# A change to a kernel

A Trainium2 kernel in Tile. Each change is traced through the code before it is run; then its result is given, and at the end why.

## The inputs

From the reference program:

~~~python
kernel_name = 'mk_cond_resid_d4_seqx_r4_9c0c0f'
~~~

The reference program's inputs, by name, type and shape:

~~~text
x: float32 [32, 64, 512]
itok_B_1_198: int32 [32]
itok_B_0_3: int32 [32]
itok_B_0_6: int32 [32]
itok_Bx257_0_4111: int32 [32, 257]
itok_B_37_3939: int32 [32]
L0_cond_weights: float32 [200, 64, 64]
L1_cond_W_base: float32 [512, 512]
L1_cond_Wt: float32 [512, 512]
L1_cond_A: float32 [4, 16, 512]
L1_cond_B_w: float32 [4, 512, 16]
L1_cond_Wp: float32 [512, 512]
L1_cond_scaling: float32 [4]
L2_cond_W: float32 [512, 512]
L2_cond_A: float32 [8, 16, 512]
L2_cond_Bm: float32 [8, 512, 16]
L2_cond_scalings: float32 [8]
L3_cond_Wq: float32 [512, 512]
L3_cond_Wk: float32 [256, 512]
L3_cond_Wv: float32 [256, 512]
L3_cond_Wo: float32 [512, 512]
L3_cond_q_norm_scale: float32 [64]
L3_cond_k_norm_scale: float32 [64]
L3_cond_k_blocks: float32 [4112, 4, 16, 64]
L3_cond_v_blocks: float32 [4112, 4, 16, 64]
~~~

## The kernel

This version passes the check below. Parts that the changes do not touch are left out, as marked.

~~~python
from contextlib import ExitStack
import concourse.bass as bass
import concourse.tile as tile
from concourse import mybir
from concourse._compat import with_exitstack
from concourse.masks import make_identity
F32 = mybir.dt.float32
I32 = mybir.dt.int32
AF = mybir.ActivationFunctionType
ALU = mybir.AluOpType
AX = mybir.AxisListType
PSUM = bass.MemoryType.PSUM
DRAM = bass.MemoryType.DRAM
B, T, D = 32, 64, 512
P = 128
NT = B * T // P
NC = D // P
H, G, HD = 8, 4, 64
BLOCK, NBLK, WINDOW = 16, 257, 256
WBLK = 21
WPOS = WBLK * BLOCK
KC = WPOS // 3
ENT = 5
E1, R1, E2, R2 = 4, 16, 8, 16
KV1, KVB = 3, 8
SCALE = 256.0**-0.5
EPS = 1e-6
# ... lines 28 to 33 left out
def cond_resid_kernel(
# ... lines 35 to 53 left out
    wqT: bass.AP,
    wkvT: bass.AP,
    woT: bass.AP,
    qns: bass.AP,
    kns: bass.AP,
    cache: bass.AP,
    invf: bass.AP,
    out: bass.AP,
):
    nc = tc.nc
    ctx.enter_context(
# ... lines 65 to 69 left out
    first.enter_context(
        tc.manual_schedule(engines={mybir.EngineType.DVE, mybir.EngineType.Activation})
    )
    const = ctx.enter_context(tc.tile_pool(name="const", bufs=1))
    wts = ctx.enter_context(tc.tile_pool(name="wts", bufs=1))
    keep = ctx.enter_context(tc.tile_pool(name="keep", bufs=1))
    dram = ctx.enter_context(tc.tile_pool(name="dram", bufs=1, space=DRAM))
    phase = ExitStack()
    lin = phase.enter_context(tc.tile_pool(name="lin", bufs=1))
# ... lines 79 to 84 stand in the diff
    def bank(name):
# ... lines 86 to 92 stand in the diff
    w0g = [lin.tile([P, PER, HD], F32, name=f"w0g{n}") for n in range(NG)]
    wds = [lin.tile([P, PER, P], F32, name=f"wd{n}") for n in range(2)]
    wq_s = wts.tile([P, NC, D], F32, name="wq_s")
    wkv_s = wts.tile([P, NC, D], F32, tag="kvo", name="wkv_s")
    prep_stack = ExitStack()
    prep = prep_stack.enter_context(tc.tile_pool(name="prep", bufs=1))
    NF = HD // 2
    ang = prep.tile([P, NT, NF], F32, name="ang")
    turns = prep.tile([P, NT * NF], F32, name="turns")
    red = prep.tile([P, NT * NF], F32, name="red")
    wbT_s = prep.tile([P, NC, D], F32, name="wbT_s")
    wb_s = prep.tile([P, NC, D], F32, name="wb_s")
    w2_s = prep.tile([P, NC, D], F32, name="w2_s")
    a2_s = prep.tile([P, NC, P], F32, name="a2_s")
    a1_s = prep.tile([P, NC, 2, N1], F32, name="a1_s")
    wt_s = prep.tile([P, NC, D], F32, name="wt_s")
# ... lines 109 to 115 stand in the diff
    def load_x(i):
        x0s[i] = xs.tile([P, D], F32, tag="x0", name=f"x0_{i}", bufs=6)
        nc.sync.dma_start(x0s[i], x[i * P : (i + 1) * P, :])
    part_i = const.tile([P, 1], I32, name="part_i")
    nc.gpsimd.iota(part_i, [[0, 1]], base=0, channel_multiplier=1)
    def part(op, by, name):
        ti = const.tile([P, 1], I32, name=name + "_i")
        nc.vector.tensor_scalar(ti, part_i, by, None, op0=op)
        tf = const.tile([P, 1], F32, name=name)
        nc.vector.tensor_copy(tf, ti)
        return tf
    t_p = part(ALU.bitwise_and, T - 1, "t_p")
# ... lines 128 to 144 stand in the diff
    adapters = []
    for name, idx, scal, ne in (("m_l1", idx1, scal1, E1), ("m_l2", idx2, scal2, E2)):
        ii = prep.tile([P, B], I32, name=name + "_i")
        nc.sync.dma_start(ii, idx.partition_broadcast(P))
        sb = prep.tile([P, ne], F32, name=name + "_s")
        nc.sync.dma_start(sb, scal.partition_broadcast(P))
        adapters.append((name, ne, ii, sb))
    for i in range(4):
        load_x(i)
    ident = const.tile([P, P], F32, name="ident")
    make_identity(nc, ident)
    for wd in wds:
# ... lines 157 to 166 stand in the diff
    def product_T(f, w, name):
        pt = bank(name)
# ... lines 169 to 179 stand in the diff
    for ic in range(NC):
        for k in range(NC):
            nc.tensor.transpose(
                turned_w[k][:, ic * P : (ic + 1) * P], wbT_s[:, ic, k * P : (k + 1) * P], ident
            )
    for k in range(NC):
# ... lines 186 to 197 stand in the diff
    for h in range(2):
        rows = slice(h * T, (h + 1) * T)
        mine = cond_f.rearrange("p (i h) -> p h i", h=2)[rows, h, :]
        nc.vector.tensor_scalar(
            wrow[rows, :], mine, float(T), t_p[rows, :], op0=ALU.mult, op1=ALU.add
        )
    def gather_w0(j):
        for n in range(PER):
            i = j * PER + n
            nc.gpsimd.indirect_dma_start(
                out=w0g[j][:, n, :],
                out_offset=None,
# ... lines 210 to 245 stand in the diff
        nc.vector.tensor_scalar(p1, p1, 4, None, op0=ALU.arith_shift_right)
        ws = const.tile([n, ki.shape[1]], F32, name=name + "_ws")
        nc.vector.tensor_scalar(ws, p1, -float(BLOCK), 0.0, op0=ALU.add, op1=ALU.max)
        nc.vector.tensor_scalar(ws, ws, float(NBLK - WBLK), None, op0=ALU.min)
        s0i = const.tile([n, ki.shape[1]], I32, name=name + "_s0i")
        nc.vector.tensor_scalar(s0i, ki, 4, None, op0=ALU.arith_shift_right)
# ... lines 252 to 272 stand in the diff
            want[:, w : w + 1],
            tab_f,
            op0=ALU.is_equal,
# ... lines 276 to 281 stand in the diff
    b_sel = {}
    m2T = prep.tile([P, D], F32, name="m2T")
    c12T = prep.tile([P, P], F32, name="c12T")
# ... lines 285 to 292 stand in the diff
                lhsT=wb_s[:, k, ic * P : (ic + 1) * P],
                rhs=w2_s[:, k, :],
                start=k == 0,
                stop=k == NC - 1,
# ... lines 297 to 302 stand in the diff
            for k in range(NC):
                nc.tensor.matmul(
                    pt[:, ic * n : (ic + 1) * n],
                    lhsT=w[:, k, ic * P : (ic + 1) * P],
                    rhs=f[:, k, :],
                    start=k == 0,
# ... lines 309 to 342 stand in the diff
    nc.vector.tensor_scalar(
        at_i, part_i, 4, E1 - 1, op0=ALU.logical_shift_right, op1=ALU.bitwise_and
    )
    e1_p = const.tile([P, 1], F32, name="e1_p")
    nc.vector.tensor_copy(e1_p, at_i)
    masks, index_f = [], []
    for (name, ne, ii, sb), ep in zip(adapters, (e1_p, e_p)):
        fi = prep.tile([P, B], F32, name=name + "_f")
        nc.vector.tensor_copy(fi, ii)
        index_f.append(fi)
        sx = prep.tile([P, ne], F32, name=name + "_x")
        sp = prep.tile([P, 1], F32, name=name + "_p")
        nc.vector.scalar_tensor_tensor(
# ... lines 356 to 359 left out
            op0=ALU.is_equal,
            op1=ALU.mult,
            accum_out=sp,
        )
        m = prep.tile([P, B], F32, name=name)
        nc.vector.tensor_scalar(m, fi, ep, sp, op0=ALU.is_equal, op1=ALU.mult)
        masks.append(m)
    pick1 = prep.tile([P, B, R1], F32, name="pick1")
    pick2 = prep.tile([P, B, R1], F32, name="pick2")
    for pick, m, n in ((pick2, masks[1], P), (pick1, masks[0], N1)):
        nc.vector.tensor_tensor(
            pick[:n],
            m[:n, :].unsqueeze(2).to_broadcast([n, B, R1]),
# ... lines 373 to 414 stand in the diff
        pos.unsqueeze(2).to_broadcast([P, NT, NF]),
        iv.unsqueeze(1).to_broadcast([P, NT, NF]),
        op=ALU.mult,
    )
    angf = ang.rearrange("p i f -> p (i f)")
    def turns_of(quarter):
        nc.vector.tensor_scalar(turns, angf, 1.0 / TWO_PI, quarter, op0=ALU.mult, op1=ALU.add)
        nc.vector.tensor_scalar(turns, turns, ROUND, None, op0=ALU.add)
        nc.vector.tensor_scalar(turns, turns, -ROUND, None, op0=ALU.add)
    def within_half(quarter):
        last = angf
        for part_of in (PI_1, PI_2, PI_3):
            nc.vector.scalar_tensor_tensor(
                red, turns, -part_of, last, op0=ALU.mult, op1=ALU.add
            )
            last = red
# ... lines 431 to 462 stand in the diff
        for c in chunks:
            nc.tensor.matmul(
                picked[c, 1],
                lhsT=m2T[:, c * P : (c + 1) * P],
                rhs=pick2.rearrange("p b r -> p (b r)"),
# ... lines 468 to 470 left out
        for c in chunks:
            for n in range(2):
                rows = slice(n * N1, (n + 1) * N1)
                nc.tensor.matmul(
                    picked[c, n],
                    lhsT=m1T[rows, c * P : (c + 1) * P],
                    rhs=pick1[rows].rearrange("p b r -> p (b r)"),
                    start=n == 0,
                    stop=True,
                )
# ... lines 481 to 486 stand in the diff
    )
    l_p = const.tile([P, 1], F32, name="l_p")
    nc.vector.tensor_copy(l_p, l_i)
    mine_e = const.tile([P, B], F32, name="mine_e")
    nc.vector.tensor_scalar(index_f[1], index_f[1], float(E1), None, op0=ALU.add)
    nc.vector.tensor_tensor(mine_e, index_f[1], index_f[0], op=ALU.subtract)
    nc.vector.scalar_tensor_tensor(
        mine_e, mine_e, l_p, index_f[0], op0=ALU.mult, op1=ALU.add
    )
    brow = const.tile([P, SETS], I32, name="brow")
    for q in range(Q):
        rows = slice(q * 2 * R1, (q + 1) * 2 * R1)
        nc.vector.tensor_scalar(
            brow[rows, :],
            mine_e.rearrange("p (s q) -> p q s", q=Q)[rows, q, :],
            float(R1),
            off_p[rows, :],
            op0=ALU.mult,
            op1=ALU.add,
        )
    own = const.tile([P, Q], F32, name="own")
    nc.vector.tensor_scalar(own, io_e[:, :Q], q_p, None, op0=ALU.is_equal)
    zs = {}
    def gather_ranked(j):
        b_sel[j] = xs.tile([P, 2, D], F32, tag="b_sel", name=f"b_sel_{j}")
        for n in range(2 * j, 2 * j + 2):
            nc.gpsimd.indirect_dma_start(
                out=b_sel[j][:, n % 2, :],
                out_offset=None,
                in_=ranked,
                in_offset=bass.IndirectOffsetOnAxis(ap=brow[:, n : n + 1], axis=0),
            )
    HT = GT // 2
# ... lines 520 to 541 stand in the diff
        zs[j] = z
    def layers12(j):
        into = x3p.tile([P, NC, GT], F32, name=f"x3T_{j}")
        pls = [bank(f"x3_{j}_{o}") for o in range(NC)]
        for o, pl in enumerate(pls):
            for c in range(NC):
                nc.tensor.matmul(
                    pl,
                    lhsT=mm_s[:, c, o * P : (o + 1) * P],
                    rhs=xTs[j][:, c, :],
# ... lines 552 to 554 left out
        for o, pl in enumerate(pls):
            for n in range(2):
                to = slice(n * HT, (n + 1) * HT)
                nc.tensor.matmul(
                    pl[:, to],
                    lhsT=b_sel[j][:, n, o * P : (o + 1) * P],
                    rhs=zs[j][:, to],
# ... lines 562 to 564 left out
            nc.scalar.copy(into[:, o, :], pl)
        xTs[j] = into
    for i in range(6, 10):
        load_x(i)
    layer0(1)
# ... lines 570 to 576 stand in the diff
    for n, (src, factor) in enumerate(((qns, -SCALE), (kns, 1.0))):
        g = prep.tile([P, HD], F32, name=f"g{n}")
        nc.sync.dma_start(g, src.partition_broadcast(P))
        nc.vector.tensor_scalar(g, g, 1.0, factor * HD**0.5, op0=ALU.add, op1=ALU.mult)
# ... lines 581 to 586 stand in the diff
    nc.vector.tensor_scalar(ent_t, ent_t, off_p[:KC, :], None, op0=ALU.add)
    lim = const.tile([KC, B], F32, name="lim")
    nc.vector.tensor_scalar(
        lim, kv_f[:KC, :], -1.0, float(NBLK * BLOCK), op0=ALU.mult, op1=ALU.add
    )
    nc.vector.tensor_scalar(lim, lim, float(T), None, op0=ALU.min)
    ent_ok = prep.tile([KC, B, ENT], F32, name="ent_ok")
    nc.vector.tensor_tensor(
        ent_ok, ent_t, lim.unsqueeze(2).to_broadcast([KC, B, ENT]), op=ALU.is_lt
    )
    tf = ent_t.rearrange("p b j -> p (b j)")
    of = ent_ok.rearrange("p b j -> p (b j)")
    nc.vector.scalar_tensor_tensor(of, tf, 0.0, of, op0=ALU.is_ge, op1=ALU.mult)
# ... lines 600 to 612 stand in the diff
    work_stack = ExitStack()
    work = far_side(work_stack, "work", 2)
    NOWN = 3 * B // NT
    def find_owners(i):
        m = work.tile([KC, NOWN, B * ENT], F32, tag="m", name=f"m_{i}", bufs=1)
        for n in range(NOWN):
            at = i * NOWN + n
            nc.vector.scalar_tensor_tensor(
                m[:, n, :],
                ent_blk,
                blk[:, at : at + 1],
                ent_tok,
                op0=ALU.is_equal,
                op1=ALU.mult,
            )
        nc.vector.tensor_reduce(owner[:, i * NOWN : (i + 1) * NOWN], m, axis=AX.X, op=ALU.max)
    tabs = {}
    def tables(j):
        for n in (1, 0):
            for i in range(j * PER, (j + 1) * PER):
                tabs[i, n] = qw.tile([P, 2, 2, NF], F32, tag=f"t{n}", name=f"t{n}_{i}", bufs=8)
                nc.vector.tensor_tensor(
                    tabs[i, n],
                    gains[:, n],
                    trig[:, :, i, :].unsqueeze(2).to_broadcast([P, 2, 2, NF]),
# ... lines 638 to 644 stand in the diff
        for part_of in turning(*args):
            part_of()
    def turning(pool, src, nh, tab, dst, name):
        a = dst.rearrange("p (h d) -> p h d", d=HD)
        s3 = src.rearrange("p (h d) -> p h d", d=HD)
        r = pool.tile([P, nh, HD], F32, tag=f"rb{nh}", name=name, bufs=1)
        def cosines():
            nc.vector.tensor_tensor(
                a,
                s3,
                tab[:, 0].rearrange("p s f -> p (s f)").unsqueeze(1).to_broadcast([P, nh, HD]),
                op=ALU.mult,
            )
        def sines():
            for s in range(2):
                to = slice(s * NF, (s + 1) * NF)
                of = slice((1 - s) * NF, (2 - s) * NF)
                nc.vector.tensor_tensor(
                    r[:, :, to],
                    s3[:, :, of],
                    tab[:, 1, s, :].unsqueeze(1).to_broadcast([P, nh, NF]),
                    op=ALU.mult,
                )
        def both_of():
            nc.vector.tensor_tensor(a, a, r, op=ALU.add)
        return cosines, sines, both_of
# ... lines 671 to 682 left out
    def keys_values(i, ssum):
# ... lines 684 to 691 left out
        nc.scalar.copy(nk[:, GW:], pkv[:, GW:])
        turned_by(work, pkv[:, :GW], G, tabs[i, 1], nk[:, :GW], f"kb_{i}")
    def put_keys(i):
        nc.sync.dma_start(newkv[i * P : (i + 1) * P, :], nks[i])
    def raw_queries(i, pq):
        for c in range(NC):
            nc.tensor.matmul(
                pq, lhsT=tokens(i, c), rhs=wq_s[:, c, :], start=c == 0, stop=c == NC - 1
            )
        qr = qrs[i] = qw.tile([P, D], F32, tag="qr", name=f"qr_{i}", bufs=4)
        nc.scalar.activation(qr, pq, AF.Square)
    def queries(i, pq, ssum):
        raw_queries(i, pq)
        sums(qrs[i], ssum)
        turned_by(qw, pq, H, tabs[i, 0], qrs[i], f"qb_{i}")
    def sums_of(i, n, name):
        return qw.tile([P, n], F32, tag=f"ss{n}", name=f"{name}_{i}", bufs=3)
    def turn_queries(i, pt):
        pt = pt.rearrange("p (c t) -> p c t", c=NC)
        for c in range(NC):
            nc.tensor.transpose(pt[:, c, :], qrs[i][:, c * P : (c + 1) * P], ident)
        qTs[i] = keepq.tile([P, 2, 2, 2, T], F32, tag="qT", name=f"qT_{i}", bufs=NT - PER)
        for gp in range(2):
            nc.scalar.copy(
# ... lines 716 to 741 stand in the diff
        ss = sums_of(i, G + H, "ss")
        keys_values(i, ss[:, :G])
        queries(i, bank(f"pq_{i}"), ss[:, G:])
        if i - 2 in qrs and i - 2 not in qTs:
            turn_back(i - 2)
        rooted(ss)
        scaled(nks[i][:, :GW], ss[:, :G], G)
        scaled(qrs[i], ss[:, G:], H)
        gather_some(stores)
# ... lines 751 to 800 stand in the diff
    def pool_of(name, bufs, **more):
        return ctx.enter_context(tc.tile_pool(name=name, bufs=bufs, reuse_waits="tile", **more))
    kvp2 = pool_of("kvp2", KVB - KV1)
    def load_old(b):
        pool = kvp if b % KVB < KV1 else kvp2
# ... lines 806 to 813 stand in the diff
        if i == 11:
            turn_back(9)
        if i == 12:
            turn_back(10)
# ... lines 818 to 825 stand in the diff
    def new_rows(b):
        rows = [new_row[:, c * B + b : c * B + b + 1] for c in range(3)]
        if b < KVB:
            now = const.tile([KC, 3], I32, name=f"now_{b}")
            nc.vector.tensor_copy(now, new_row.rearrange("k (c b) -> k b c", c=3)[:, b, :])
            rows = [now[:, c : c + 1] for c in range(3)]
        for c in range(3):
            nc.gpsimd.indirect_dma_start(
                out=kvts[b][:, c, :],
                out_offset=None,
                in_=newkv,
                in_offset=bass.IndirectOffsetOnAxis(ap=rows[c], axis=0),
                bounds_check=B * T - 1,
                oob_is_err=False,
            )
    def last_queries(i, pq):
        ss = sums_of(i, H, "qss")
        queries(i, pq, ss)
        rooted(ss)
        scaled(qrs[i], ss, H)
    last_queries(11, bank("pq_11"))
    new_rows(0)
    last_queries(12, bank("pq_12"))
# ... lines 849 to 855 left out
    att = pool_of("att", 2)
    ps_s = pool_of("ps_s", 3, space=PSUM)
    ps_t = pool_of("ps_t", 3, space=PSUM)
    ps_v = pool_of("ps_v", 1, space=PSUM)
    ps_f = pool_of("ps_f", 1, space=PSUM)
# ... lines 861 to 863 left out
        nc.scalar.activation(far, dist, AF.Square, bias=ncent[:, b : b + 1])
# ... lines 865 to 873 left out
        pk = ps_t.tile([P, 512], F32, tag="tr", name=f"pk_{b}_{gp}")
# ... lines 875 to 881 left out
    def scores_of(b, gp):
        pss, both = [], []
        tot = att.tile([P, 2], F32, tag="tot", name=f"tot_{b}_{gp}", bufs=4)
        for g2 in range(2):
            rows = slice(g2 * HD, (g2 + 1) * HD)
# ... lines 887 to 921 left out
            pp = ps_t.tile([P, 512], F32, tag="tr", name=f"pp_{b}_{gp}_{g2}")
# ... lines 923 to 949 left out
    def project(i):
# ... lines 951 to 968 left out
        y = att.tile([P, D], F32, tag="y", name=f"y_{i}", bufs=2)
        nc.scalar.copy(y, pf)
# ... lines 971 to 974 left out
    for n in range(-5, N + 3):
        if n == 8:
            first.close()
        if 0 <= n + 10 < N and steps[n + 10][1] == 0 and steps[n + 10][0] >= KV1:
            new_rows(steps[n + 10][0])
        if 0 <= n + 5 < N:
# ... lines 981 to 987 stand in the diff
            values_of(*steps[n - 1], pTs.pop(n - 1))
        if n % 4 == 1 and 0 <= (n - 5) // 4 < NT:
            project((n - 5) // 4)
        if 0 <= n + 2 < N:
            ss[n + 2] = finish(*ss[n + 2])
# ... lines 993 to 997 left out
            mask_in(steps[n + 4][0])
        if n == -5:
            last_queries(14, ps_v.tile([P, D], F32, tag="o", name="pq_14"))
            nc.scalar.activation(seen, seen, AF.Exp)
# ... lines 1002 to 1016 stand in the diff
    def flat(v, *shape):
        return np.ascontiguousarray(v).reshape(shape)
    wq = a["L3_cond_Wq"].reshape(2, 2, 2, HD, D).transpose(0, 2, 1, 3, 4).reshape(D, D)
    wo = a["L3_cond_Wo"].reshape(D, 2, 2, 2, HD).transpose(1, 3, 2, 4, 0)
    cache = np.stack([a["L3_cond_k_blocks"], a["L3_cond_v_blocks"]], axis=2)
    return {
        "x": flat(a["x"], B * T, D),
        "cond": a["itok_B_1_198"],
        "idx1": a["itok_B_0_3"],
        "idx2": a["itok_B_0_6"],
        "table": a["itok_Bx257_0_4111"],
        "kvlen": a["itok_B_37_3939"],
        "w0": flat(a["L0_cond_weights"], -1, HD),
        "wbT": flat(a["L1_cond_W_base"].T, D, D),
        "wt": a["L1_cond_Wt"],
        "a1T": flat(a["L1_cond_A"].transpose(2, 0, 1), D, E1 * R1),
        "b1": flat(a["L1_cond_B_w"].transpose(1, 0, 2), D, E1 * R1),
        "wpT": flat(a["L1_cond_Wp"].T, D, D),
        "scal1": a["L1_cond_scaling"],
        "w2T": flat(a["L2_cond_W"].T, D, D),
        "a2T": flat(a["L2_cond_A"].transpose(2, 0, 1), D, E2 * R2),
        "b2": flat(a["L2_cond_Bm"].transpose(0, 2, 1), E2 * R2, D),
        "scal2": a["L2_cond_scalings"],
        "wqT": flat(wq.T, D, D),
# ... lines 1041 to 1066 left out
~~~

## The check

Each version is built for the chip and then run in the instruction-level simulator with its race detector on. The run must end, and the outputs must be finite and agree with the reference within bounds. A version can fail by a data race, a semaphore race, a deadlock, NaN or inf, wrong values, a read of memory that it has not written, or a refusal by the build. The simulator fills memory that was never written with NaN and refuses most reads of bytes that still belong to an earlier tile. Tile gives a tile its slot at its first write; tiles of one tag take their slots in the order in which the code first writes them, while other ready work may be reordered; a deadlock over slots is found when the kernel is built.

## Change 1, to the kernel above

~~~diff
--- before.py
+++ after.py
@@ -79,6 +79,10 @@
     xs = phase.enter_context(tc.tile_pool(name="xs", bufs=2))
     ps_stack = ExitStack()
     ps_mm = ps_stack.enter_context(tc.tile_pool(name="ps_mm", bufs=8, space=PSUM))
+    def far_side(stack, name, bufs):
+        pool = tc.tile_pool(name=name, bufs=bufs, side="right", reuse_waits="tile")
+        return stack.enter_context(pool)
+    kvp = far_side(ctx, "kvp", KV1)
     newkv = dram.tile([B * T, 2 * G * HD], F32, name="newkv")
     windows = {b: dram.tile([KC, 6 * G * HD], F32, name=f"window{b}") for b in range(KV1, B)}
     ranked = dram.tile([E1 * R1 + E2 * R2, D], F32, name="ranked")
@@ -86,7 +90,7 @@
         return ps_mm.tile([P, 512], F32, tag="mm", name=name)
     cond_i = const.tile([P, B], I32, name="cond_i")
     kv_i = const.tile([P, B], I32, name="kv_i")
-    kvc_i = const.tile([B, 1], I32, name="kvc_i")
+    kvq_i = const.tile([P, 1], I32, name="kvq_i")
     N1 = E1 * R1
     NG, GT = 4, 512
     PER = GT // P
@@ -109,7 +113,7 @@
     b1_s = prep.tile([P, NC, N1], F32, name="b1_s")
     wp_s = prep.tile([P, NC, D], F32, name="wp_s")
     iv = prep.tile([P, HD // 2], F32, name="iv")
-    tab_i = prep.tile([B, NBLK], I32, name="tab_i")
+    tab_i = prep.tile([P, NBLK], I32, name="tab_i")
     x0s = {}
     def load_rows(t, src, eng):
         eng.dma_start(t, src.rearrange("(c p) n -> p c n", p=P))
@@ -128,17 +132,24 @@
     off_p = part(ALU.bitwise_and, BLOCK - 1, "off_p")
     e_p = part(ALU.logical_shift_right, 4, "e_p")
     q_p = part(ALU.logical_shift_right, 5, "q_p")
-    nc.sync.dma_start(cond_i, cond.partition_broadcast(P))
-    nc.sync.dma_start(a1_s[:, :, 0, :], a1T.rearrange("(p c) n -> p c n", c=NC))
-    for w_s, w, form in ((wt_s, wt, "(p c) n -> c p n"), (wbT_s, wbT, 0), (w2_s, w2T, 0)):
-        w = w.rearrange(form or "(c p) n -> c p n", p=P)
+    eps_t = const.tile([P, 1], F32, name="eps_t")
+    nc.vector.memset(eps_t, EPS * HD)
+    seen = const.tile([P, 1], F32, name="seen")
+    def load_quarters(w_s, w):
         for c in range(NC):
             eng = nc.scalar if c % 2 else nc.sync
-            eng.dma_start(w_s[:, c, :], w[c])
-    nc.sync.dma_start(kvc_i, kvlen.unsqueeze(1))
-    nc.sync.dma_start(tab_i, table)
+            eng.dma_start(w_s[:, c, :], w[c * P : (c + 1) * P, :])
+    nc.sync.dma_start(cond_i, cond.partition_broadcast(P))
+    load_quarters(wbT_s, wbT)
+    for q in range(4):
+        nc.scalar.dma_start(kvq_i[q * B : (q + 1) * B, :], kvlen.unsqueeze(1))
+    for q in range(4):
+        nc.scalar.dma_start(tab_i[q * B : (q + 1) * B, :], table)
+    nc.scalar.copy(seen, eps_t)
+    load_quarters(w2_s, w2T)
     nc.sync.dma_start(kv_i, kvlen.partition_broadcast(P))
-    for w_s, w in ((b1_s, b1), (wp_s, wpT)):
+    nc.sync.dma_start(a1_s[:, :, 0, :], a1T.rearrange("(p c) n -> p c n", c=NC))
+    for w_s, w in ((wt_s, wt), (b1_s, b1), (wp_s, wpT)):
         nc.sync.dma_start(w_s, w.rearrange("(p c) n -> p c n", c=NC))
     load_rows(a2_s, a2T, nc.sync)
     nc.sync.dma_start(iv, invf.partition_broadcast(P))
@@ -157,10 +168,6 @@
         nc.gpsimd.memset(wd, 0.0)
     ones = const.tile([P, P], F32, name="ones")
     nc.vector.memset(ones, 1.0)
-    eps_t = const.tile([P, 1], F32, name="eps_t")
-    nc.vector.memset(eps_t, EPS * HD)
-    seen = const.tile([P, 1], F32, name="seen")
-    nc.scalar.copy(seen, eps_t)
     def keep_given(w, c):
         diag = w[:, c, c * P : (c + 1) * P]
         nc.vector.tensor_tensor(diag, diag, ident, op=ALU.add)
@@ -169,11 +176,6 @@
         for k in range(NC):
             nc.tensor.matmul(pt, lhsT=f(k), rhs=w[:, k, :], start=k == 0, stop=k == NC - 1)
         return pt
-    m1T = prep.tile([P, D], F32, name="m1T")
-    nc.vector.tensor_copy(a1_s[:, :, 1, :], a1_s[:, :, 0, :])
-    nc.vector.tensor_copy(
-        m1T, product_T(lambda k: a1_s[:, k].rearrange("p n r -> p (n r)"), wt_s, "pa1")
-    )
     for c in range(NC):
         keep_given(wbT_s, c)
     turned_w = [bank(f"pw_{k}") for k in range(NC)]
@@ -186,12 +188,6 @@
         copy = nc.scalar.copy if k % 2 else nc.vector.tensor_copy
         copy(wb_s[:, k, :], turned_w[k])
         keep_given(w2_s, k)
-    def iota_f(shape, pattern, base, mult, name, pool=prep):
-        t = pool.tile(shape, F32, name=name)
-        nc.gpsimd.iota(
-            t, pattern, base=base, channel_multiplier=mult, allow_small_or_imprecise_dtypes=True
-        )
-        return t
     cond_f = const.tile([P, B], F32, name="cond_f")
     nc.vector.tensor_copy(cond_f, cond_i)
     wrow = const.tile([P, NT], I32, name="wrow")
@@ -210,36 +206,32 @@
                 in_=w0,
                 in_offset=bass.IndirectOffsetOnAxis(ap=wrow[:, i : i + 1], axis=0),
             )
+    WQ = WBLK // 3
+    def iota_f(shape, pattern, base, mult, name, pool=prep):
+        t = pool.tile(shape, F32, name=name)
+        nc.gpsimd.iota(
+            t, pattern, base=base, channel_multiplier=mult, allow_small_or_imprecise_dtypes=True
+        )
+        return t
     dist = iota_f([P, WPOS], [[-1, WPOS]], 0, 0, "dist", const)
     io_e = iota_f([P, R1], [[1, R1]], 0, 0, "io_e")
-    io_slot = iota_f([B, NBLK], [[1, NBLK]], 0, 0, "io_slot")
-    io_w = iota_f([B, WBLK + ENT], [[1, WBLK + ENT]], 0, 0, "io_w")
+    io_slot = iota_f([P, NBLK], [[1, NBLK]], 0, 0, "io_slot")
+    io_w = iota_f([P, WQ], [[1, WQ]], -WQ, 0, "io_w")
     ent_t = iota_f([KC, B, ENT], [[0, B], [BLOCK, ENT]], 0, 0, "ent_t")
     ent_base = iota_f([KC, B, ENT], [[T, B], [0, ENT]], 1, 0, "ent_base")
-    sel = prep.tile([WBLK, WPOS], F32, name="sel")
+    sel = prep.tile([WQ, KC], F32, name="sel")
     nc.gpsimd.memset(sel, 1.0)
     nc.gpsimd.affine_select(
-        sel, sel, [[1, WPOS]], ALU.is_ge, 0.0, base=0, channel_multiplier=-BLOCK
+        sel, sel, [[1, KC]], ALU.is_ge, 0.0, base=0, channel_multiplier=-BLOCK
     )
     nc.gpsimd.affine_select(
-        sel, sel, [[-1, WPOS]], ALU.is_ge, 0.0, base=BLOCK - 1, channel_multiplier=BLOCK
-    )
-    gather_w0(0)
+        sel, sel, [[-1, KC]], ALU.is_ge, 0.0, base=BLOCK - 1, channel_multiplier=BLOCK
+    )
+    for j in range(NG):
+        gather_w0(j)
     for i in range(4, 6):
         load_x(i)
     nc.sync.dma_start(ranked[N1:, :], b2)
-    load_rows(wkv_s, wkvT, nc.sync)
-    load_rows(wq_s, wqT, nc.sync)
-    for j in range(1, NG):
-        gather_w0(j)
-    kv_f = const.tile([P, B], F32, name="kv_f")
-    nc.vector.tensor_copy(kv_f, kv_i)
-    pos = const.tile([P, NT], F32, name="pos")
-    for h in range(2):
-        rows = slice(h * T, (h + 1) * T)
-        mine = kv_f.rearrange("p (i h) -> p h i", h=2)[rows, h, :]
-        nc.vector.tensor_scalar(pos[rows, :], mine, t_p[rows, :], None, op0=ALU.add)
-    nc.vector.tensor_scalar(dist, dist, t_p, None, op0=ALU.add)
     def blocks_of(ki, n, name):
         p1 = const.tile([n, ki.shape[1]], I32, name=name + "_p1")
         nc.vector.tensor_scalar(p1, ki, 1, None, op0=ALU.add)
@@ -252,21 +244,20 @@
         s0 = const.tile([n, ki.shape[1]], F32, name=name + "_s0")
         nc.vector.tensor_copy(s0, s0i)
         return ws, s0
-    ws, s0 = blocks_of(kv_i, P, "row")
-    kvmod = const.tile([P, B], F32, name="kvmod")
-    nc.vector.scalar_tensor_tensor(kvmod, s0, -float(BLOCK), kv_f, op0=ALU.mult, op1=ALU.add)
-    ncent = const.tile([P, B], F32, name="ncent")
-    nc.vector.scalar_tensor_tensor(ncent, ws, -float(BLOCK), kv_f, op0=ALU.mult, op1=ALU.add)
-    nc.vector.tensor_scalar(ncent, ncent, -(WINDOW - 1) / 2.0, None, op0=ALU.add)
-    wsc, s0c = blocks_of(kvc_i, B, "col")
-    tab_f = prep.tile([B, NBLK], F32, name="tab_f")
+    wsc, s0c = blocks_of(kvq_i, P, "col")
+    tab_f = prep.tile([P, NBLK], F32, name="tab_f")
     nc.vector.tensor_copy(tab_f, tab_i)
-    want = prep.tile([B, WBLK + ENT], F32, name="want")
-    nc.vector.tensor_scalar(want[:, :WBLK], io_w[:, :WBLK], wsc, None, op0=ALU.add)
-    nc.vector.tensor_scalar(want[:, WBLK:], io_w[:, :ENT], s0c, None, op0=ALU.add)
-    win = prep.tile([B, WBLK + ENT], F32, name="win")
-    hit = prep.tile([B, NBLK], F32, name="hit")
-    for w in range(WBLK + ENT):
+    first_q = const.tile([P, 1], F32, name="first_q")
+    nc.vector.tensor_scalar(first_q, q_p, 0.0, None, op0=ALU.is_equal)
+    origin = const.tile([P, 1], F32, name="origin")
+    nc.vector.scalar_tensor_tensor(origin, s0c, float(WQ), wsc, op0=ALU.add, op1=ALU.subtract)
+    nc.vector.scalar_tensor_tensor(origin, origin, first_q, wsc, op0=ALU.mult, op1=ALU.add)
+    nc.vector.scalar_tensor_tensor(origin, q_p, float(WQ), origin, op0=ALU.mult, op1=ALU.add)
+    want = prep.tile([P, WQ], F32, name="want")
+    nc.vector.tensor_scalar(want, io_w, origin, None, op0=ALU.add)
+    win = prep.tile([P, WQ], F32, name="win")
+    hit = prep.tile([P, NBLK], F32, name="hit")
+    for w in range(WQ):
         nc.vector.scalar_tensor_tensor(
             hit,
             io_slot,
@@ -276,6 +267,20 @@
             op1=ALU.mult,
             accum_out=win[:, w : w + 1],
         )
+    kv_f = const.tile([P, B], F32, name="kv_f")
+    nc.vector.tensor_copy(kv_f, kv_i)
+    pos = const.tile([P, NT], F32, name="pos")
+    for h in range(2):
+        rows = slice(h * T, (h + 1) * T)
+        mine = kv_f.rearrange("p (i h) -> p h i", h=2)[rows, h, :]
+        nc.vector.tensor_scalar(pos[rows, :], mine, t_p[rows, :], None, op0=ALU.add)
+    nc.vector.tensor_scalar(dist, dist, t_p, None, op0=ALU.add)
+    ws, s0 = blocks_of(kv_i, P, "row")
+    kvmod = const.tile([P, B], F32, name="kvmod")
+    nc.vector.scalar_tensor_tensor(kvmod, s0, -float(BLOCK), kv_f, op0=ALU.mult, op1=ALU.add)
+    ncent = const.tile([P, B], F32, name="ncent")
+    nc.vector.scalar_tensor_tensor(ncent, ws, -float(BLOCK), kv_f, op0=ALU.mult, op1=ALU.add)
+    nc.vector.tensor_scalar(ncent, ncent, -(WINDOW - 1) / 2.0, None, op0=ALU.add)
     mm_s = lin.tile([P, NC, D], F32, name="mm_s")
     SETS, Q = B // 4, 4
     a_sel = lin.tile([P, NC, B, 2, R1], F32, name="a_sel")
@@ -285,8 +290,22 @@
     p1 = prep.tile([N1, D], F32, name="p1")
     pbT = prep.tile([P, NC, N1], F32, name="pbT")
     nc.vector.memset(c12T, 0.0)
+    winT = prep.tile([WQ, P], F32, name="winT")
+    entd = prep.tile([B, B, ENT], F32, name="entd")
+    def turn_win():
+        pw = bank("pw")
+        nc.tensor.transpose(pw[:WQ, :], win, ident)
+        nc.vector.tensor_copy(winT, pw[:WQ, :])
+        nc.vector.tensor_tensor(
+            entd,
+            ident[:B, :B].unsqueeze(2).to_broadcast([B, B, ENT]),
+            win[:B, :ENT].unsqueeze(1).to_broadcast([B, B, ENT]),
+            op=ALU.mult,
+        )
     pms = [bank(f"pm_{ic}") for ic in range(NC)]
     for k in range(NC):
+        if k == NC - 1:
+            turn_win()
         for ic in range(NC):
             nc.tensor.matmul(
                 pms[ic],
@@ -297,6 +316,45 @@
             )
     for ic in range(NC):
         nc.scalar.copy(mm_s[:, ic, :], pms[ic])
+    pb = bank("pb")
+    nc.tensor.matmul(pb[:KC, : 3 * B], lhsT=sel, rhs=winT[:, B:], start=True, stop=True)
+    nc.tensor.matmul(
+        pb[:KC, 3 * B : 3 * B + B * ENT],
+        lhsT=ones[:B, :KC],
+        rhs=entd.rearrange("b c j -> b (c j)"),
+        start=True,
+        stop=True,
+    )
+    blk = const.tile([KC, 3 * B], F32, name="blk")
+    nc.vector.tensor_copy(blk, pb[:KC, : 3 * B])
+    old_row = const.tile([KC, 3 * B], I32, name="old_row")
+    nc.vector.tensor_scalar(
+        old_row, blk, float(BLOCK), off_p[:KC, :], op0=ALU.mult, op1=ALU.add
+    )
+    ent_blk = const.tile([KC, B * ENT], F32, name="ent_blk")
+    nc.vector.tensor_copy(ent_blk, pb[:KC, 3 * B : 3 * B + B * ENT])
+    kvts = {}
+    def gather_old(b):
+        t = kvp.tile([KC, 3, 2 * G * HD], F32, tag="kvt", name=f"old_{b}")
+        rows = const.tile([KC, 3], I32, name=f"at_{b}")
+        nc.vector.tensor_copy(rows, old_row.rearrange("k (c b) -> k b c", c=3)[:, b, :])
+        for c in range(3):
+            nc.gpsimd.indirect_dma_start(
+                out=t[:, c, :],
+                out_offset=None,
+                in_=cache,
+                in_offset=bass.IndirectOffsetOnAxis(ap=rows[:, c : c + 1], axis=0),
+            )
+        if b < KV1:
+            kvts[b] = t
+        else:
+            nc.sync.dma_start(windows[b], t.rearrange("k c n -> k (c n)"))
+    old = list(range(B))[::-1]
+    def gather_some(n):
+        for _ in range(n):
+            if old:
+                gather_old(old.pop(0))
+    gather_some(1)
     def product(w, f, n, name):
         pt = bank(name)
         for ic in range(NC):
@@ -309,34 +367,6 @@
                     stop=k == NC - 1,
                 )
         return pt[:, : NC * n].rearrange("p (c n) -> p c n", c=NC)
-    nc.scalar.copy(pbT, product(wp_s, b1_s, N1, "pb1"))
-    nc.scalar.copy(m2T, product_T(lambda k: a2_s[:, k, :], wb_s, "pa2"))
-    xTs = {}
-    def weights0(j):
-        wd = wds[j % 2]
-        for h in range(2):
-            half = slice(h * T, (h + 1) * T)
-            nc.vector.tensor_tensor(
-                wd[half, :, half],
-                w0g[j][half, :, :],
-                ident[half, half].unsqueeze(1).to_broadcast([T, PER, T]),
-                op=ALU.add,
-            )
-    def layer0(j):
-        wd = wds[j % 2]
-        t = xs.tile([P, NC, GT], F32, tag="xT", name=f"x1T_{j}", bufs=2)
-        for c in range(NC):
-            p0 = bank(f"p0_{j}_{c}")
-            for n in range(PER):
-                nc.tensor.matmul(
-                    p0[:, n * P : (n + 1) * P],
-                    lhsT=x0s[j * PER + n][:, c * P : (c + 1) * P],
-                    rhs=wd[:, n, :],
-                    start=True,
-                    stop=True,
-                )
-            nc.scalar.copy(t[:, c, :], p0)
-        xTs[j] = t
     same_r = const.tile([P, R1], F32, name="same_r")
     nc.vector.tensor_scalar(same_r, io_e, off_p, None, op0=ALU.is_equal)
     at_i = const.tile([P, 1], I32, name="at_i")
@@ -373,42 +403,45 @@
             same_r[:n, :].unsqueeze(1).to_broadcast([n, B, R1]),
             op=ALU.mult,
         )
+    m1T = prep.tile([P, D], F32, name="m1T")
+    nc.vector.tensor_copy(a1_s[:, :, 1, :], a1_s[:, :, 0, :])
+    nc.vector.tensor_copy(
+        m1T, product_T(lambda k: a1_s[:, k].rearrange("p n r -> p (n r)"), wt_s, "pa1")
+    )
+    nc.scalar.copy(pbT, product(wp_s, b1_s, N1, "pb1"))
+    nc.scalar.copy(m2T, product_T(lambda k: a2_s[:, k, :], wb_s, "pa2"))
+    xTs = {}
+    def weights0(j):
+        wd = wds[j % 2]
+        for h in range(2):
+            half = slice(h * T, (h + 1) * T)
+            nc.vector.tensor_tensor(
+                wd[half, :, half],
+                w0g[j][half, :, :],
+                ident[half, half].unsqueeze(1).to_broadcast([T, PER, T]),
+                op=ALU.add,
+            )
+    def layer0(j):
+        wd = wds[j % 2]
+        t = xs.tile([P, NC, GT], F32, tag="xT", name=f"x1T_{j}", bufs=2)
+        for c in range(NC):
+            p0 = bank(f"p0_{j}_{c}")
+            for n in range(PER):
+                nc.tensor.matmul(
+                    p0[:, n * P : (n + 1) * P],
+                    lhsT=x0s[j * PER + n][:, c * P : (c + 1) * P],
+                    rhs=wd[:, n, :],
+                    start=True,
+                    stop=True,
+                )
+            nc.scalar.copy(t[:, c, :], p0)
+        xTs[j] = t
+    gather_some(1)
+    load_rows(wkv_s, wkvT, nc.sync)
+    load_rows(wq_s, wqT, nc.sync)
     weights0(0)
     weights0(1)
-    pc = bank("pc")
-    for k in range(NC):
-        nc.tensor.matmul(
-            pc[:, :N1], lhsT=a2_s[:, k, :], rhs=pbT[:, k, :], start=k == 0, stop=k == NC - 1
-        )
-    nc.scalar.copy(c12T[:, N1:], pc[:, :N1])
-    pp1 = bank("pp1")
-    for k in range(NC):
-        nc.tensor.matmul(
-            pp1[:N1, :], lhsT=pbT[:, k, :], rhs=w2_s[:, k, :], start=k == 0, stop=k == NC - 1
-        )
-    nc.scalar.copy(p1, pp1[:N1, :])
-    nc.sync.dma_start(ranked[:N1, :], p1)
-    pw = bank("pw")
-    nc.tensor.transpose(pw[:WBLK, :B], win[:, :WBLK], ident[:B, :B])
-    winT = prep.tile([WBLK, B], F32, name="winT")
-    nc.vector.tensor_copy(winT, pw[:WBLK, :B])
-    entd = prep.tile([B, B, ENT], F32, name="entd")
-    nc.vector.tensor_tensor(
-        entd,
-        ident[:B, :B].unsqueeze(2).to_broadcast([B, B, ENT]),
-        win[:, WBLK:].unsqueeze(1).to_broadcast([B, B, ENT]),
-        op=ALU.mult,
-    )
-    p12 = bank("p12")
-    nc.tensor.matmul(
-        p12, lhsT=c12T, rhs=pick2.rearrange("p b r -> p (b r)"), start=True, stop=True
-    )
-    nc.vector.tensor_tensor(
-        pick1[N1:],
-        p12[N1:, :].rearrange("p (b r) -> p b r", r=R1),
-        masks[0][N1:, :].unsqueeze(2).to_broadcast([N1, B, R1]),
-        op=ALU.mult,
-    )
+    gather_some(1)
     trig = keep.tile([P, 2, NT, NF], F32, name="trig")
     nc.vector.tensor_tensor(
         ang,
@@ -431,32 +464,33 @@
         nc.vector.tensor_scalar(red, red, quarter * TWO_PI, PI_MAX, op0=ALU.add, op1=ALU.min)
         nc.vector.tensor_scalar(red, red, -PI_MAX, None, op0=ALU.max)
     turns_of(0.25)
+    within_half(0.25)
+    gather_some(1)
+    pc = bank("pc")
+    for k in range(NC):
+        nc.tensor.matmul(
+            pc[:, :N1], lhsT=a2_s[:, k, :], rhs=pbT[:, k, :], start=k == 0, stop=k == NC - 1
+        )
+    nc.scalar.copy(c12T[:, N1:], pc[:, :N1])
+    pp1 = bank("pp1")
+    for k in range(NC):
+        nc.tensor.matmul(
+            pp1[:N1, :], lhsT=pbT[:, k, :], rhs=w2_s[:, k, :], start=k == 0, stop=k == NC - 1
+        )
+    nc.scalar.copy(p1, pp1[:N1, :])
+    nc.sync.dma_start(ranked[:N1, :], p1)
+    p12 = bank("p12")
+    nc.tensor.matmul(
+        p12, lhsT=c12T, rhs=pick2.rearrange("p b r -> p (b r)"), start=True, stop=True
+    )
+    nc.vector.tensor_tensor(
+        pick1[N1:],
+        p12[N1:, :].rearrange("p (b r) -> p b r", r=R1),
+        masks[0][N1:, :].unsqueeze(2).to_broadcast([N1, B, R1]),
+        op=ALU.mult,
+    )
+    gather_some(1)
     layer0(0)
-    pe = bank("pe")
-    nc.tensor.matmul(
-        pe[:KC, : B * ENT],
-        lhsT=ones[:B, :KC],
-        rhs=entd.rearrange("b c j -> b (c j)"),
-        start=True,
-        stop=True,
-    )
-    pb = bank("pb")
-    for c in range(3):
-        nc.tensor.matmul(
-            pb[:KC, c * B : (c + 1) * B],
-            lhsT=sel[:, c * KC : (c + 1) * KC],
-            rhs=winT,
-            start=True,
-            stop=True,
-        )
-    ent_blk = const.tile([KC, B * ENT], F32, name="ent_blk")
-    nc.vector.tensor_copy(ent_blk, pe[:KC, : B * ENT])
-    blk = const.tile([KC, 3 * B], F32, name="blk")
-    nc.vector.tensor_copy(blk, pb[:KC, : 3 * B])
-    old_row = const.tile([KC, 3 * B], I32, name="old_row")
-    nc.vector.tensor_scalar(
-        old_row, blk, float(BLOCK), off_p[:KC, :], op0=ALU.mult, op1=ALU.add
-    )
     for half in range(2):
         chunks = range(2 * half, 2 * half + 2)
         picked = {(c, n): bank(f"psel_{c}_{n}") for c in chunks for n in range(2)}
@@ -481,6 +515,7 @@
         for c in chunks:
             for n, copy in enumerate((nc.scalar.copy, nc.vector.tensor_copy)):
                 copy(a_sel[:, c, :, n, :], picked[c, n].rearrange("p (b r) -> p b r", r=R1))
+        gather_some(1)
     l_i = const.tile([P, 1], I32, name="l_i")
     nc.vector.tensor_scalar(
         l_i, part_i, 4, 1, op0=ALU.logical_shift_right, op1=ALU.bitwise_and
@@ -520,22 +555,21 @@
     def ranks(j):
         pz = bank(f"z_{j}")
         for n in range(2):
-            to = slice(n * HT, (n + 1) * HT)
-            b0 = (2 * j + n) * Q
             for c in range(NC):
-                nc.tensor.matmul(
-                    pz[:, to],
-                    lhsT=a_sel[:, c, b0 : b0 + Q].rearrange("p q l r -> p (q l r)"),
-                    rhs=xTs[j][:, c, to],
-                    start=c == 0,
-                    stop=c == NC - 1,
-                )
+                for q in range(Q):
+                    b = n * Q + q
+                    nc.tensor.matmul(
+                        pz[q * 2 * R1 : (q + 1) * 2 * R1, n * T : (n + 1) * T],
+                        lhsT=a_sel[:, c, j * 2 * Q + b].rearrange("p l r -> p (l r)"),
+                        rhs=xTs[j][:, c, b * T : (b + 1) * T],
+                        start=c == 0,
+                        stop=c == NC - 1,
+                    )
         z = xs.tile([P, GT], F32, tag="z", name=f"zs_{j}", bufs=2)
         for n in range(2):
-            to = slice(n * HT, (n + 1) * HT)
             nc.vector.tensor_tensor(
-                z[:, to].rearrange("p (b t) -> p b t", t=T),
-                pz[:, to].rearrange("p (b t) -> p b t", t=T),
+                z[:, n * HT : (n + 1) * HT].rearrange("p (b t) -> p b t", t=T),
+                pz[:, n * T : (n + 1) * T].unsqueeze(1).to_broadcast([P, Q, T]),
                 own.unsqueeze(2).to_broadcast([P, Q, T]),
                 op=ALU.mult,
             )
@@ -570,7 +604,7 @@
     for n, quarter in enumerate((0.25, 0.0)):
         if n:
             turns_of(quarter)
-        within_half(quarter)
+            within_half(quarter)
         nc.scalar.activation(trig[:, n].rearrange("p i f -> p (i f)"), red, AF.Sin)
     ranks(0)
     gains = const.tile([P, 2, 2, 2, NF], F32, name="gains")
@@ -581,6 +615,8 @@
         nc.vector.tensor_copy(gains[:, n, 0], g.rearrange("p (s f) -> p s f", s=2))
         nc.vector.tensor_scalar(gains[:, n, 1, 0], g[:, NF:], -1.0, None, op0=ALU.mult)
         nc.vector.tensor_copy(gains[:, n, 1, 1], g[:, :NF])
+    gather_ranked(0)
+    gather_some(1)
     nc.vector.tensor_tensor(
         ent_t, ent_t, kvmod[:KC, :].unsqueeze(2).to_broadcast([KC, B, ENT]), op=ALU.subtract
     )
@@ -600,13 +636,11 @@
     nc.vector.tensor_tensor(ent_t, ent_t, ent_base, op=ALU.add)
     ent_tok = const.tile([KC, B * ENT], F32, name="ent_tok")
     nc.vector.tensor_tensor(ent_tok, tf, of, op=ALU.mult)
+    gather_some(1)
+    gather_ranked(1)
     owner = const.tile([KC, 3 * B], F32, name="owner")
     new_row = const.tile([KC, 3 * B], I32, name="new_row")
     prep_stack.close()
-    def far_side(stack, name, bufs):
-        pool = tc.tile_pool(name=name, bufs=bufs, side="right", reuse_waits="tile")
-        return stack.enter_context(pool)
-    kvp = far_side(ctx, "kvp", KV1)
     x3p = far_side(ctx, "x3p", 1)
     keepq = far_side(ctx, "keepq", 1)
     qw = far_side(ctx, "qw", 2)
@@ -638,7 +672,7 @@
                     op=ALU.mult,
                 )
     GW = G * HD
-    kvts, qTs, qrs, nks = {}, {}, {}, {}
+    qTs, qrs, nks = {}, {}, {}
     def tokens(i, c):
         return xTs[i // PER][:, c, (i % PER) * P : (i % PER + 1) * P]
     def turned_by(*args):
@@ -716,26 +750,6 @@
                 qTs[i][:, gp].rearrange("p b h t -> p h b t"),
                 pt[:, 2 * gp : 2 * gp + 2, :].rearrange("p h (b t) -> p h b t", b=2),
             )
-    def gather_old(b):
-        t = kvp.tile([KC, 3, 2 * G * HD], F32, tag="kvt", name=f"old_{b}")
-        for c in range(3):
-            nc.gpsimd.indirect_dma_start(
-                out=t[:, c, :],
-                out_offset=None,
-                in_=cache,
-                in_offset=bass.IndirectOffsetOnAxis(
-                    ap=old_row[:, c * B + b : c * B + b + 1], axis=0
-                ),
-            )
-        if b < KV1:
-            kvts[b] = t
-        else:
-            nc.sync.dma_start(windows[b], t.rearrange("k c n -> k (c n)"))
-    old = list(range(B))[::-1]
-    def gather_some(n):
-        for _ in range(n):
-            if old:
-                gather_old(old.pop(0))
     def turn_back(i):
         turn_queries(i, bank(f"qT_ps_{i}"))
     def both(i, stores):
@@ -751,50 +765,54 @@
         put_keys(i)
     for i in range(10, 14):
         load_x(i)
-    gather_ranked(0)
-    gather_some(2)
-    gather_ranked(1)
-    gather_some(1)
-    gather_some(4)
-    gather_ranked(2)
     layers12(0)
     tables(0)
+    gather_some(1)
     for i in range(3):
         find_owners(i)
+    gather_some(1)
     ranks(1)
     weights0(2)
     weights0(3)
+    gather_some(1)
+    gather_ranked(2)
     tables(1)
     for i in range(3, 6):
         find_owners(i)
+    gather_some(1)
     layers12(1)
     both(0, 1)
     gather_ranked(3)
     both(1, 1)
     both(2, 1)
-    both(3, 2)
+    both(3, 1)
     layer0(2)
     for i in range(14, 16):
         load_x(i)
-    both(4, 2)
+    both(4, 1)
     both(5, 1)
     both(6, 1)
-    both(7, 2)
-    gather_some(B)
+    both(7, 1)
     ranks(2)
     turn_back(6)
     for i in range(6, 11):
         find_owners(i)
+        if i % 2:
+            gather_some(1)
     layer0(3)
     layers12(2)
     turn_back(7)
     ranks(3)
     for i in range(11, 16):
         find_owners(i)
+        if i % 2:
+            gather_some(1)
     none = const.tile([KC, 3 * B], F32, name="none")
     nc.vector.tensor_scalar(none, owner, 0.0, 2.0 * B * T, op0=ALU.is_equal, op1=ALU.mult)
     nc.vector.scalar_tensor_tensor(new_row, owner, -1.0, none, op0=ALU.add, op1=ALU.add)
+    gather_some(1)
     tables(2)
+    gather_some(1)
     tables(3)
     layers12(3)
     phase.close()
@@ -806,8 +824,10 @@
         kvts[b] = pool.tile([KC, 3, 2 * G * HD], F32, tag="kvt", name=f"kvt_{b}")
         nc.sync.dma_start(kvts[b].rearrange("k c n -> k (c n)"), windows[b])
     for i in range(8, 11):
-        both(i, 0)
-    load_old(KV1)
+        load_old(i - 8 + KV1)
+        both(i, 2 if i == 8 else B)
+    for i in (6, 7):
+        load_old(i)
     for i in range(11, NT):
         ss = sums_of(i, G, "kss")
         keys_values(i, ss)
@@ -818,8 +838,6 @@
         rooted(ss)
         scaled(nks[i][:, :GW], ss, G)
         put_keys(i)
-        if i != NT - 2:
-            load_old(i - 7 if i < NT - 2 else KVB - 1)
     work_stack.close()
     wo_s = wts.tile([P, NC, D], F32, tag="kvo", name="wo_s")
     load_rows(wo_s, woT, nc.sync)
@@ -981,7 +999,7 @@
             keys_of(*steps[n + 5])
         if n in (3, 7, 11, 15):
             i = NT - PER + n // 4
-            turn_queries(i, ps_t.tile([P, D], F32, tag="tr", name=f"qT_ps_{i}"))
+            turn_queries(i, ps_f.tile([P, D], F32, tag="f", name=f"qT_ps_{i}"))
         if 0 <= n < N:
             pTs[n] = turned(*steps[n], ss.pop(n))
         if 0 <= n - 1 < N:
@@ -1002,15 +1020,17 @@
         if n == -4:
             pq = ps_f.tile([P, D], F32, tag="f", name="pq_15")
             raw_queries(NT - 1, pq)
+            raw = qw.tile([P, D], F32, tag="raw", name="raw_15", bufs=1)
+            nc.scalar.copy(raw, pq)
         if n == 0:
             rstd = sums_of(NT - 1, H, "qss")
             sums(qrs[NT - 1], rstd)
             nc.vector.tensor_scalar(rstd, rstd, EPS * HD, None, op0=ALU.add)
             nc.gpsimd.tensor_tensor(rstd, rstd, minus_half, op=ALU.pow)
-            parts = turning(qw, pq, H, tabs[NT - 1, 0], qrs[NT - 1], "qb_15")
-        if 1 <= n <= 3:
-            parts[n - 1]()
-        if n == 7:
+            parts = turning(qw, raw, H, tabs[NT - 1, 0], qrs[NT - 1], "qb_15")
+        if n in (5, 6, 9):
+            parts[(5, 6, 9).index(n)]()
+        if n == 13:
             scaled(qrs[NT - 1], rstd, H)
 def _laid_out(a):
     import numpy as np
~~~

### Trace

1. Hunks in order.
 - `far_side` and `kvp` (3 slots, right side) move ahead of `prep`.
 - `kvc_i` [32,1] becomes `kvq_i` [128,1]; `tab_i` becomes [128,257].
 - Loads are reordered, `load_quarters` is new, and `eps_t`/`seen` move up.
 - `m1T` moves later.
 - `io_slot` goes to 128 partitions, `io_w` and `sel` are reshaped with WQ = 7; all four `gather_w0` run together.
 - `origin`/`want`/`win` are built on 128 partitions.
 - `turn_win` (bank `pw`), bank `pb` (now also holding the entry product), `blk`, `old_row` and `gather_old` move early; index copies `at_{b}` are new.
 - `pc`, `pp1` and `p12` move later, with `gather_some(1)` spread between.
 - `ranks` writes 32-partition pieces of `pz`.
 - `within_half(0.25)` runs early.
 - The gather counts in the main sequence change; `load_old` calls move.
 - Transposes of late queries go to `ps_f`; a `raw` tile in `qw` is new.

2. Window index arithmetic. WPOS = 21·16 = 336, KC = 112, and WQ = 7 gives 7·16 = 112. `first_q` is 1 for partitions 0–31. `origin` goes (s0c + 7 − wsc), then ·first_q + wsc, then + 7·q_p. So q=0 gives s0+7, q=1 ws+7, q=2 ws+14, q=3 ws+21. `io_w` runs −7..−1, so `want` is s0..s0+6 for q=0 and ws..ws+6, ws+7..ws+13, ws+14..ws+20 for the others. That is the old 21 blocks plus at least the 5 entries. Every column of `win` is written by `accum_out=win[:, w : w + 1]`, w = 0..6. `kvq_i` and `tab_i` are filled for all 128 partitions by four DMAs each. Closed.

3. The bank `pb`. `winT[:, B:]` is [7, 96], column (q−1)·32+b, matching `blk` column c·32+b. `sel` is [7,112], one run of 16 per row. The second matmul fills columns 96..255, under 512. Its start flag clears bits over the bank, but the first product is already complete and nothing accumulates on it later. The Trainium skill's PSUM page says only bits, not data, are cleared. `entd` uses `win[:B, :ENT]`, which is s0..s0+4. Closed.

4. Does `turn_win` upset the open `pms` groups? `pw_0..3` and `pm_0..3` take eight banks; `pw` takes the slot of `pw_0`, released by its copy into `wb_s`. The transpose writes a bank other than the four open ones. The DVE copy of `winT` waits on a PE transpose, which waits on `win`, earlier on DVE. No cycle.

5. `ranks`. For each n and c, q = 0..3 writes `pz[q*32:(q+1)*32, n*64:(n+1)*64]`, with K = 128 and M = 32. Start partitions 0/32/64/96 are the legal column positions in the skill's TensorE page. Start at c=0 clears bank × quadrant q; within one n, each quadrant holds a single group of four matmuls. n=1 begins after n=0 ends for that quadrant. `pz` has columns 0..127 written, exactly the ones read by `pz[:, n * T : (n + 1) * T].unsqueeze(1)`. `own` keeps partition group q for batch q, so zero blocks elsewhere match the old masking. Closed.

6. Space during `prep`. `kvp` adds 3·6144 = 18432 bytes beside it. The printed tiles give roughly 73 KB for `prep`, 41 KB for `xs`, 33 KB for `lin`, 16 KB for `wts`, 4 KB for `keep` and about 10 KB for `const`: about 196 KB in thousands of bytes against about 212,800. It closes for the printed tiles. Later `qw` grows by 2048 bytes for `raw`; the `work` pool's tiles are partly left out, so that total cannot be formed.

7. Late query 15. `raw` copies `pq` at n = −4, freeing `ps_f` for the transposes at n = 3, 7, 11, 15. `parts` is made at n = 0, run at 5, 6, 9, and `scaled` at 13, before i = 15 is transposed at n = 15. `qrs[15]` holds squares, summed at n = 0 before `cosines` overwrites it at n = 5. Closed.

8. Who writes `windows[b]` before `load_old(b)` reads it? `old = list(range(B))[::-1]` pops 31, 30, ..., 0. `gather_old` stores to `windows[b]` for b ≥ 3. The old code emptied the list by `gather_some(B)` before any `load_old`; that line is removed, so the remaining calls must be counted.
 - After its definition: 1 (b=31).
 - Before `load_rows(wkv_s...)`: 2. After `weights0(1)`: 3. After `within_half(0.25)`: 4. Before `layer0(0)`: 5.
 - Inside `for half in range(2)`: 7.
 - After `gather_ranked(0)`: 8. After `ent_tok`: 9.
 - After `tables(0)`: 10. After `find_owners` 0–2: 11. After `weights0(3)`: 12. After `find_owners` 3–5: 13.
 - `both(0,1)` to `both(3,1)`: 17. `both(4,1)` to `both(7,1)`: 21.
 - `if i % 2` over 6..10 (7, 9): 23. Over 11..15 (11, 13, 15): 26.
 - After `new_row`: 27. After `tables(2)`: 28.
 The 28th pop is 31 − 27 = 4. Left over: 3, 2, 1, 0.

9. The next loop reads
 `load_old(i - 8 + KV1)` then `both(i, 2 if i == 8 else B)`.
 At i = 8 the first statement is `load_old(3)`: `nc.sync.dma_start(kvts[b]..., windows[b])` with b = 3. Only afterwards does `both(8, 2)` call `gather_old(3)`, whose `nc.sync.dma_start(windows[b], ...)` is the only printed write of `windows[3]`. Could dependency tracking repair the order? It follows the code order: read first, write second, so it yields a write-after-read edge, keeping the wrong order. `windows3` is a DRAM tile with no earlier write. At i = 9, `load_old(4)` is fine (pop 28), and `both(9, B)` takes 1 and 0.

10. Could an unseen call supply the 29th pop? `gather_some` is defined in a printed hunk, and the main sequence after it is printed nearly whole; up to `load_old(3)` the left-out lines lie in helper bodies and operand lists. `both` shows a single `gather_some(stores)`. The intended count of three leftovers (2, 1, 0) would fit `2 if i == 8`, but the printed calls leave four.

11. Slots of `kvp`. Each gather with b ≥ 3 is released by its store; b = 2, 1, 0 take the three slots last, and no `load_old` into `kvp` (b = 8 or more) occurs before that. No cycle there.

12. Weighing. Index arithmetic, banks and `ranks` close; the later space total stays unformed. The certain fault is the load of `windows[3]` one gather early, on every schedule. The bytes have never been written when read, so the forecast is a refused or NaN-filled read of unwritten memory; NaN reaching an output would be the same fault seen later.

Verdict before the run: it reads memory that it has not written, or goes out of bounds (chance of passing: 6 in 100).

### Result

The version was refused by the build.

~~~text
AssertionError: matmul output free dimension mismatch: expected 128 (rhs free dimension), but got 512
  line 1084, in kernel: cond_resid_kernel(tc, *args)
  line 308, in cond_resid_kernel: turn_win()
  line 297, in turn_win: nc.tensor.transpose(pw[:WQ, :], win, ident)
~~~

## Trying a fix

The message sets an expected free size of 128 against an output of 512, at `nc.tensor.transpose(pw[:WQ, :], win, ident)`. `bank` returns `[P, 512]`, so `pw[:WQ, :]` is 7 by 512. `win` is `[P, WQ]`, and its transpose is 7 by 128. The change widened the batch rows to all 128 partitions and replaced the old `:B` bound by an open slice. The next line, `nc.vector.tensor_copy(winT, pw[:WQ, :])`, has the same slip, since `winT` is `[WQ, P]`. Both need the bound `:P`; narrowing `bank` would break its other users. The build stopped before the order fault of steps 8 and 9, which stands: 28 pops precede `load_old(3)`, and the store to `windows[3]` comes in the following `both(8, 2)`. The load has to follow that call in the loop.

~~~diff
--- before.py
+++ after.py
@@ -295,6 +295,6 @@
     def turn_win():
         pw = bank("pw")
-        nc.tensor.transpose(pw[:WQ, :], win, ident)
-        nc.vector.tensor_copy(winT, pw[:WQ, :])
+        nc.tensor.transpose(pw[:WQ, :P], win, ident)
+        nc.vector.tensor_copy(winT, pw[:WQ, :P])
         nc.vector.tensor_tensor(
             entd,
@@ -825,6 +825,6 @@
         nc.sync.dma_start(kvts[b].rearrange("k c n -> k (c n)"), windows[b])
     for i in range(8, 11):
+        both(i, 2 if i == 8 else B)
         load_old(i - 8 + KV1)
-        both(i, 2 if i == 8 else B)
     for i in (6, 7):
         load_old(i)
~~~

The transpose and its copy now both cover 7 by 128, which fills `winT` exactly. With the calls swapped, `windows[3]` is stored before it is loaded, while windows 4 and 5 were stored earlier; no slot count changes. What remains is what the early refusal hid: the space that `kvp` takes beside `prep`, the added `raw` tile beside pools with left-out tiles, and the partition-tiled matmuls of `ranks`. These look sound in the printed lines, so passing is somewhat more likely than not. Chance of passing: 66 in 100.

The patched version was refused by the build.

~~~text
ValueError: Not enough space for pool "work" with 12.75 kb per partition, max_allocated=0 in MemoryType.SB. There was 11.3125 kb per partition left
  Pool allocated at kernel.py:84
  line 1084, in kernel: cond_resid_kernel(tc, *args)
~~~

### A second try, on top of the first

The run shows that the transpose fault is gone and that a space fault hidden behind it now shows. Pool "work" asks 12.75 kb per partition and finds 11.3125, so 1.4375 are missing. The change enlarges two pools that are live beside it. Its tile `raw = qw.tile([P, D], ...)` adds 512 words, 2 kb, to `qw` for that pool's whole life. Its 32 `at_{b}` tiles add 1 kb to `const` if each is padded to 32 bytes. Yet `raw` is first written at n == -4, after `work_stack.close()`. A repair can take at least 1.4375 kb from what stands beside `work` and keep the copy that frees `ps_f`. Pool `att` opens after `work` and `phase` have closed and lives through the loop, so `raw` belongs there. Removing it would hold the bank again.

~~~diff
--- before.py
+++ after.py
@@ -1021,5 +1021,5 @@
             pq = ps_f.tile([P, D], F32, tag="f", name="pq_15")
             raw_queries(NT - 1, pq)
-            raw = qw.tile([P, D], F32, tag="raw", name="raw_15", bufs=1)
+            raw = att.tile([P, D], F32, tag="raw", name="raw_15", bufs=1)
             nc.scalar.copy(raw, pq)
         if n == 0:
~~~

Taking 2 kb out of `qw` leaves 13.3125 kb for a pool of 12.75, so `work` fits with 0.5625 to spare. The tile keeps its tag, single buffer and users. During the loop the total of `qw` and `att` is what the change already planned, but `att` has left-out tiles, so its own fit is likely rather than certain. Numeric and ordering faults in the moved gathers could still show, since no version has run yet. Chance of passing: 72 in 100.

The patched version passed the check.

The run confirms that 2 kb taken from `qw` lets `work` fit and that `att` has room; the patched version was not run on a chip. The patch cures the faults for the check. The swap was not tested alone, and each `load_old` there now follows its `both`. "The load has to follow that call" is too strong: another `gather_some(1)` before the loop would also store `windows[3]` first. The room in `att`, with left-out tiles, was a guess.

## Why change 1 failed

The Trainium skill's TensorE page gives a transpose as a matmul, `out = in.T @ identity`, so the output is as wide as `ident`. The removed block kept to this by slicing both dimensions, `pw[:WBLK, :B]` with `ident[:B, :B]`.

The second fault follows from space: pools open at the same time must fit in a partition together, and a tile counts in its pool beside every such pool, even before its first write. Before the change `qw` had no `raw`.

On a chip. The build refuses this version, so no program exists and nothing reaches a chip.

The trace in hindsight. Step 4 missed the first fault. What it says of banks holds, but it asked only about banks and cycles ("The transpose writes a bank other than the four open ones") and never set the shapes of `pw[:WQ, :]`, `win` and `ident` side by side. All of them were printed.

Step 6 noted the growth of `qw` but left the total open, and there a second fault lay. The size of `work` could not be read from the printed lines. That `raw` first serves after `work` has closed could be, and so could the choice of `att`.

Steps 8 to 10 recount correctly: 28 gathers precede the i = 8 trip, the last being b = 4, so `load_old(3)` reads `windows[3]` before its only store. The build stopped earlier, so no run shows this fault by itself. The patched version does not have it: `both(8, 2)` now stores b = 3 before the load.

To carry over. When a change alters a transpose's operand, its identity or its output view, compare the output view's free size with the identity's width, then with the tile it is copied into. Do this before looking at bank reuse or ordering. When it adds a tile with a tag of its own, add its size, times its `bufs`, to every moment at which its pool is open. Where room is short, a pool that opens after the tightest moment is one place for it, if its first use allows.
